# A change to a kernel

A Trainium2 kernel in raw Bass. Each change is traced through the code before it is run; then its result is given, and at the end why.

## The inputs

From the reference program:

~~~python
kernel_name = 'mk_dlrm_tower_d1_rec_r8_7f6306'
~~~

The reference program's inputs, by name, type and shape:

~~~text
r_dense_features: float32 [512, 128]
ids: int32 [512, 26]
tbl_0: float32 [125000, 128]
tbl_1: float32 [1000, 128]
tbl_2: float32 [12500, 128]
tbl_3: float32 [12500, 128]
tbl_4: float32 [12500, 128]
tbl_5: float32 [1250, 128]
tbl_6: float32 [1000, 128]
tbl_7: float32 [12500, 128]
tbl_8: float32 [12500, 128]
tbl_9: float32 [1250, 128]
tbl_10: float32 [12500, 128]
tbl_11: float32 [12500, 128]
tbl_12: float32 [1250, 128]
tbl_13: float32 [12500, 128]
tbl_14: float32 [1000, 128]
tbl_15: float32 [1250, 128]
tbl_16: float32 [1250, 128]
tbl_17: float32 [1250, 128]
tbl_18: float32 [1000, 128]
tbl_19: float32 [1000, 128]
tbl_20: float32 [1000, 128]
tbl_21: float32 [1000, 128]
tbl_22: float32 [1000, 128]
tbl_23: float32 [1250, 128]
tbl_24: float32 [1250, 128]
tbl_25: float32 [1250, 128]
W_top1: float32 [607, 512]
b_top1: float32 [512]
W_top2: float32 [512, 256]
b_top2: float32 [256]
W_top3: float32 [256, 1]
~~~

## The kernel

This version passes the check below.

~~~python
from contextlib import ExitStack
import concourse.bass as bass
from concourse import mybir
F32 = mybir.dt.float32
I32 = mybir.dt.int32
U32 = mybir.dt.uint32
F32R = mybir.dt.float32r
ALU = mybir.AluOpType
ACT = mybir.ActivationFunctionType
P = 128
B = 512
D = 128
F = 26
N = F + 1
TILES = B // P
H1, H2 = 512, 256
QUAD = 32
QUADS = P // QUAD
BLOCKS = P // QUADS
CHUNKS = 6
REPEAT = 2
ROWS = N + REPEAT
FIRST_SLOT = [6, 12, 18, 0]
LATE_SLOT = 24
TABLE_ROWS = [125000, 1000, 12500, 12500, 12500, 1250, 1000, 12500, 12500, 1250, 12500, 12500, 1250,
              12500, 1000, 1250, 1250, 1250, 1000, 1000, 1000, 1000, 1000, 1250, 1250, 1250]
LOOKED_UP = 11
TP = 125
SPREAD = 112
by_size = sorted(range(F), key=lambda f: TABLE_ROWS[f])
LOOKUPS = by_size[:LOOKED_UP]
GATHERED = by_size[LOOKED_UP:]
SLOT_TABLE = [None] + GATHERED + LOOKUPS
TURNED = 1 + len(GATHERED)
NBLK = [TABLE_ROWS[f] // TP for f in LOOKUPS]
MAX_BLOCKS = max(NBLK)
SIZES = sorted(set(NBLK))
RAW = 3
PARTS = 2
HOT = 16
SUMS = 4
FIRST_HOT = [sum(NBLK[:j]) for j in range(LOOKED_UP)]
assert all(TABLE_ROWS[f] % TP == 0 for f in LOOKUPS)
PER_GROUP = 4
GROUPS = [list(range(a, min(a + PER_GROUP, TURNED))) for a in range(0, TURNED, PER_GROUP)]
NG = len(GROUPS)
TURNS = [(t, g) for t in range(TILES) for g in range(NG)]
QUARTERS = H1 // P
KEEP = 2
IDS_PARTS = [(0, 1), (1, 4), (4, LOOKED_UP)]
WEIGHTS_AFTER = 6
LOOK_TURNS = [(step, n) for n in range(LOOKED_UP) for step in ("look", "turn")]
TENSOR_STEPS = LOOK_TURNS + [
    ("turn", 11), ("products", 0), ("turn", 12), ("products", 1), ("layer1", 0), ("turn", 13), ("products", 2),
    ("turn", 14), ("layer2", 0), ("layer1", 1), ("turn", 15), ("layer3", 0), ("products", 3), ("layer2", 1),
    ("layer1", 2), ("layer3", 1), ("layer2", 2), ("layer1", 3), ("layer3", 2), ("layer2", 3), ("layer3", 3),
]
VECTOR_STEPS = [
    ("turn", 11), ("weights", 0), ("products", 0), ("turn", 12), ("products", 1), ("turn", 13), ("turn", 14),
    ("products", 2), ("turn", 15), ("layer3", 0), ("products", 3), ("layer3", 1), ("layer3", 2), ("layer3", 3),
]
SCALAR_STEPS = [
    ("products", 0), ("extra", 3), ("products", 1), ("layer1", 0), ("products", 2), ("layer2", 0), ("layer1", 1),
    ("products", 3), ("layer2", 1), ("layer1", 2), ("layer2", 2), ("layer1", 3), ("layer2", 3),
]
def product_rows():
    where = {}
    for q in range(QUADS):
        for c in range(CHUNKS):
            late = q == QUADS - 1 and c < N - LATE_SLOT
            m = LATE_SLOT + c if late else FIRST_SLOT[q] + c
            for n in range(m):
                where[c, QUAD * q + n] = (n, m)
            if late:
                for n in range(c):
                    where[c, QUAD * q + N + n] = (n, c)
    assert sorted(where.values()) == [(n, m) for n in range(N) for m in range(n + 1, N)]
    return where
def dlrm_tower(nc, dense, idx_rows, ids_look, tables, w1, w2, small, out):
    with ExitStack() as ctx:
        def sb(name, shape, dt=F32):
            return ctx.enter_context(nc.sbuf_tensor(name, shape, dt))
        def psum(name, shape):
            return ctx.enter_context(nc.psum_tensor(name, shape, F32))
        def sem(name):
            return ctx.enter_context(nc.semaphore(name))
        idx = sb("idx", [P, TILES, F], I32)
        dense_rows = sb("dense_rows", [P, TILES, D])
        vecs = sb("vecs", [P, KEEP, TURNED - 1, D])
        vecs_t = sb("vecs_t", [P, TILES, P, ROWS])
        dense_t = sb("dense_t", [P, TILES, P])
        ident = sb("ident", [P, P])
        w1_sb = sb("w1_sb", [P, 2 + CHUNKS, H1])
        w_dense = sb("w_dense", [P, H1])
        w2_sb = sb("w2_sb", [P, H1 // P, H2])
        small_sb = sb("small_sb", [P, 8])
        b1_col, b2_col, w3_col = small_sb[:, 0:4], small_sb[:, 4:6], small_sb[:, 6:8]
        prods = sb("prods", [P, 2, CHUNKS, P])
        h1 = sb("h1", [P, 2, H1 // P, P])
        h2 = sb("h2", [P, 2, H2 // P, P])
        y_sb = sb("y_sb", [1, B])
        ids_all = sb("ids_all", [P, LOOKED_UP, B], I32)
        row_of = sb("row_of", [P, len(SIZES), MAX_BLOCKS])
        table = sb("table", [P, RAW, MAX_BLOCKS, D])
        table_hi = sb("table_hi", [P, PARTS, MAX_BLOCKS, D], F32R)
        table_lo = sb("table_lo", [P, PARTS, MAX_BLOCKS, D], F32R)
        one_hot = sb("one_hot", [P, HOT, B], F32R)
        turned = [psum(f"turned{i}", [P, PER_GROUP, P]) for i in range(2)]
        gram = [psum(f"gram{i}", [P, BLOCKS, QUAD]) for i in range(2)]
        looked_up = [g[:, h * BLOCKS // 2:(h + 1) * BLOCKS // 2, :].rearrange("p b s -> p (b s)")
                     for h in range(2) for g in gram]
        h1_ps = psum("h1_ps", [P, H1 // P, P])
        h2_ps = psum("h2_ps", [P, H1 // P, P])
        idx_in = sem("idx_in")
        dense_in = sem("dense_in")
        w_in = sem("w_in")
        ids_in = [sem(f"ids_in{i}") for i in range(len(IDS_PARTS))]
        table_in = [sem(f"table_in{i}") for i in range(RAW)]
        rows_ok = sem("rows_ok")
        hi_ok = sem("hi_ok")
        lo_ok = sem("lo_ok")
        hot_ok = sem("hot_ok")
        hot_used = sem("hot_used")
        look_out = sem("look_out")
        gathered = [[sem(f"gathered{t}_{g}") for g in range(NG)] for t in range(TILES)]
        ident_zero = sem("ident_zero")
        ident_ok = sem("ident_ok")
        prods_zero = sem("prods_zero")
        w_dense_ok = sem("w_dense_ok")
        turned_ok = sem("turned_ok")
        slots_act = sem("slots_act")
        slots_dve = sem("slots_dve")
        extra_out = sem("extra_out")
        gram_ok = sem("gram_ok")
        prods_dve = sem("prods_dve")
        prods_act = sem("prods_act")
        h1_ok = sem("h1_ok")
        h1_out = sem("h1_out")
        h2_ok = sem("h2_ok")
        h2_out = sem("h2_out")
        y_ok = sem("y_ok")
        y_out = sem("y_out")
        stored = sem("stored")
        BY_ENGINE = 2 * (QUADS + 1)
        def looked(j):
            return FIRST_HOT[j] + NBLK[j]
        def turn_is_out(engine, n):
            if n < LOOKED_UP:
                engine.wait_ge(slots_act, n + 1)
            else:
                engine.wait_ge(slots_dve, n + 1 - LOOKED_UP)
        def load_table(engine, j):
            f = LOOKUPS[j]
            rows = tables[f].rearrange("(p c) d -> p c d", p=TP)
            if j >= RAW:
                engine.wait_ge(lo_ok, j - RAW + 1)
            for a, b in [(0, SPREAD), (SPREAD, TP)]:
                engine.dma_start(table[a:b, j % RAW, 0:NBLK[j], :], rows[a:b]).then_inc(table_in[j % RAW], 16)
        def copy_slots(engine, copy, done, n):
            t, g = TURNS[n]
            engine.wait_ge(turned_ok, n + 1)
            slots = GROUPS[g]
            copy(vecs_t[:, t, :, slots[0]:slots[-1] + 1].rearrange("d r s -> d s r"),
                 turned[n % 2][:, 0:len(slots), :]).then_inc(done, 1)
        def copy_products(engine, copy, done, t, quads):
            engine.wait_ge(gram_ok, t + 1)
            if t >= 2:
                engine.wait_ge(h1_ok, t - 1)
            for i, q in enumerate(quads):
                src = gram[t % 2][QUAD * q:QUAD * (q + 1), :, :]
                for k in [3, 0, 1, 2]:
                    copy(prods[QUAD * k:QUAD * k + ROWS, t % 2, :, q::QUADS],
                         src[0:ROWS, :, FIRST_SLOT[k]:FIRST_SLOT[k] + CHUNKS]
                         .rearrange("p b c -> p c b")).then_inc(done, 1)
                engine.wait_ge(done, BY_ENGINE * t + (QUADS + 1) * i + 1)
                copy(prods[QUAD * 3:QUAD * 3 + N, t % 2, 0:N - LATE_SLOT, q::QUADS],
                     src[0:N, :, LATE_SLOT:N].rearrange("p b c -> p c b")).then_inc(done, 1)
        block = ctx.enter_context(nc.Block())
        @block.sync
        def _(sp):
            def load_ids(i):
                a, b = IDS_PARTS[i]
                sp.dma_start(ids_all[:, a:b, :].rearrange("p j b -> p (j b)"),
                             ids_look[0:1, a * B:b * B].to_broadcast([P, (b - a) * B])).then_inc(ids_in[i], 16)
            sp.dma_start(idx[:], idx_rows).then_inc(idx_in, 16)
            load_ids(0)
            sp.dma_start(dense_rows[:], dense).then_inc(dense_in, 16)
            load_table(sp, 1)
            load_ids(1)
            load_table(sp, 2)
            load_ids(2)
            for j in range(3, LOOKED_UP):
                load_table(sp, j)
                if j == WEIGHTS_AFTER:
                    sp.dma_start(w1_sb[:], w1).then_inc(w_in, 16)
                    sp.dma_start(w2_sb[:], w2).then_inc(w_in, 16)
                    sp.dma_start(small_sb[:], small).then_inc(w_in, 16)
            sp.wait_ge(y_out, TILES)
            sp.dma_start(out.rearrange("b o -> o b"), y_sb[:]).then_inc(stored, 16)
            sp.wait_ge(stored, 16)
        @block.gpsimd
        def _(pool):
            def gather(t, g):
                if t >= KEEP:
                    pool.wait_ge(turned_ok, NG * (t - KEEP) + g + 1)
                for s in GROUPS[g]:
                    if s:
                        f = SLOT_TABLE[s]
                        nc.gpsimd.indirect_dma_start(
                            out=vecs[:, t % KEEP, s - 1, :], out_offset=None, in_=tables[f],
                            in_offset=bass.IndirectOffsetOnAxis(
                                ap=idx[:, t, f:f + 1].bitcast(U32), axis=0),
                        ).then_inc(gathered[t][g], 16)
            for i, nb in enumerate(SIZES):
                nc.gpsimd.iota(row_of[:, i, 0:nb], pattern=[[1, nb]], base=0, channel_multiplier=nb,
                               allow_small_or_imprecise_dtypes=True).then_inc(rows_ok, 1)
            nc.gpsimd.memset(ident[:], 0.0).then_inc(ident_zero, 1)
            pool.wait_ge(ident_zero, 1)
            nc.gpsimd.affine_select(out=ident[:], in_=ident[:], compare_op=ALU.not_equal, fill=1.0, base=0,
                                    pattern=[[-1, P]], channel_multiplier=1).then_inc(ident_ok, 1)
            pool.wait_ge(idx_in, 16)
            for t, g in TURNS:
                gather(t, g)
        @block.tensor
        def _(pe):
            def mlp1(t):
                pe.wait_ge(prods_dve, BY_ENGINE * (t + 1))
                pe.wait_ge(prods_act, BY_ENGINE * (t + 1))
                if t == 0:
                    pe.wait_ge(w_in, 48)
                    pe.wait_ge(w_dense_ok, 1)
                if t >= 1:
                    pe.wait_ge(h1_out, QUARTERS * t)
                for o in range(QUARTERS):
                    cols = slice(o * P, (o + 1) * P)
                    nc.tensor.matmul(h1_ps[:, o, :], w_dense[:, cols], dense_t[:, t, :], start=True, stop=False)
                    for c in range(CHUNKS):
                        mm = nc.tensor.matmul(h1_ps[:, o, :], w1_sb[:, 2 + c, cols], prods[:, t % 2, c, :],
                                              start=False, stop=(c == CHUNKS - 1))
                mm.then_inc(h1_ok, 1)
            def mlp2(t):
                pe.wait_ge(h1_out, QUARTERS * (t + 1))
                if t >= 1:
                    pe.wait_ge(y_out, t)
                for o in range(H2 // P):
                    for c in range(H1 // P):
                        mm = nc.tensor.matmul(h2_ps[:, o, :], w2_sb[:, c, o * P:(o + 1) * P], h1[:, t % 2, c, :],
                                              start=(c == 0), stop=(c == H1 // P - 1))
                mm.then_inc(h2_ok, 1)
            def mlp3(t):
                pe.wait_ge(h2_out, 2 * (t + 1))
                for c in range(H2 // P):
                    mm = nc.tensor.matmul(h2_ps[0:1, 3, :], w3_col[:, c:c + 1], h2[:, t % 2, c, :],
                                          start=(c == 0), stop=(c == H2 // P - 1))
                mm.then_inc(y_ok, 1)
            def turn(n):
                t, g = TURNS[n]
                slots = GROUPS[g]
                pe.wait_ge(gathered[t][g], 16 * sum(s > 0 for s in slots))
                if n >= 2:
                    turn_is_out(pe, n - 2)
                for i, s in enumerate(slots):
                    mm = nc.tensor.transpose(turned[n % 2][:, i, :],
                                             vecs[:, t % KEEP, s - 1, :] if s else dense_rows[:, t, :], ident[:])
                mm.then_inc(turned_ok, 1)
            def look_up(j):
                if j >= SUMS:
                    pe.wait_ge(look_out, j - SUMS + 1)
                pe.wait_ge(hi_ok, j + 1)
                for c in range(NBLK[j]):
                    k = FIRST_HOT[j] + c
                    pe.wait_ge(hot_ok, k + 1)
                    nc.tensor.matmul(looked_up[j % SUMS], table_hi[0:TP, j % PARTS, c, :], one_hot[0:TP, k % HOT, :],
                                     start=(c == 0), stop=False)
                pe.wait_ge(lo_ok, j + 1)
                for c in range(NBLK[j]):
                    k = FIRST_HOT[j] + c
                    nc.tensor.matmul(looked_up[j % SUMS], table_lo[0:TP, j % PARTS, c, :], one_hot[0:TP, k % HOT, :],
                                     start=False, stop=(c == NBLK[j] - 1)).then_inc(hot_used, 1)
            def products(t):
                turn_is_out(pe, min(NG * (t + 1), LOOKED_UP) - 1)
                turn_is_out(pe, NG * (t + 1) - 1)
                pe.wait_ge(extra_out, 2 * (t + 1))
                if t == 0:
                    pe.wait_ge(look_out, LOOKED_UP)
                if t >= 2:
                    pe.wait_ge(prods_dve, BY_ENGINE * (t - 1))
                    pe.wait_ge(prods_act, BY_ENGINE * (t - 1))
                for blk in range(BLOCKS):
                    for q in range(QUADS):
                        x = vecs_t[:, t, QUADS * blk + q, :]
                        mm = nc.tensor.matmul(gram[t % 2][QUAD * q:QUAD * q + ROWS, blk, 0:N], x[:, 0:ROWS],
                                              x[:, 0:N], start=True, stop=True)
                mm.then_inc(gram_ok, 1)
            pe.wait_ge(ident_ok, 1)
            pe.wait_ge(dense_in, 16)
            for step, i in TENSOR_STEPS:
                if step == "turn":
                    turn(i)
                elif step == "look":
                    look_up(i)
                elif step == "products":
                    products(i)
                elif step == "layer1":
                    mlp1(i)
                elif step == "layer2":
                    mlp2(i)
                else:
                    mlp3(i)
        @block.vector
        def _(dve):
            def copy_y(t):
                dve.wait_ge(y_ok, t + 1)
                nc.vector.tensor_copy(y_sb[:, t * P:(t + 1) * P], h2_ps[0:1, 3, :]).then_inc(y_out, 1)
            def make_one_hot(j):
                if j == 0:
                    dve.wait_ge(rows_ok, len(SIZES))
                for i, (a, b) in enumerate(IDS_PARTS):
                    if j == a:
                        dve.wait_ge(ids_in[i], 16)
                for c in range(NBLK[j]):
                    k = FIRST_HOT[j] + c
                    if k >= HOT:
                        dve.wait_ge(hot_used, k - HOT + 1)
                    at = row_of[0:TP, SIZES.index(NBLK[j]), c:c + 1]
                    nc.vector.tensor_scalar(one_hot[0:TP, k % HOT, :], ids_all[0:TP, j, :], at, None,
                                            ALU.is_equal).then_inc(hot_ok, 1)
            def split_table(j):
                dve.wait_ge(hi_ok, j + 1)
                if j >= PARTS:
                    dve.wait_ge(hot_used, looked(j - PARTS))
                nc.vector.tensor_tensor(table_lo[0:TP, j % PARTS, 0:NBLK[j], :], table[0:TP, j % RAW, 0:NBLK[j], :],
                                        table_hi[0:TP, j % PARTS, 0:NBLK[j], :].bitcast(F32),
                                        ALU.subtract).then_inc(lo_ok, 1)
            nc.vector.memset(prods[:], 0.0).then_inc(prods_zero, 1)
            for j in range(LOOKED_UP):
                make_one_hot(j)
                split_table(j)
            dve.wait_ge(prods_zero, 1)
            for step, i in VECTOR_STEPS:
                if step == "turn":
                    copy_slots(dve, nc.vector.tensor_copy, slots_dve, i)
                elif step == "products":
                    copy_products(dve, nc.vector.tensor_copy, prods_dve, i, [0, 1])
                elif step == "weights":
                    dve.wait_ge(w_in, 48)
                    nc.vector.tensor_tensor(w_dense[:], w1_sb[:, 0, :], w1_sb[:, 1, :], ALU.add)\
                        .then_inc(w_dense_ok, 1)
                else:
                    copy_y(i)
        @block.scalar
        def _(act):
            def relu1(t):
                if t == 0:
                    act.wait_ge(w_in, 48)
                if t >= 2:
                    act.wait_ge(h2_ok, t - 1)
                act.wait_ge(h1_ok, t + 1)
                for o in range(H1 // P):
                    nc.scalar.activation(h1[:, t % 2, o, :], h1_ps[:, o, :], ACT.Relu,
                                         bias=b1_col[:, o:o + 1]).then_inc(h1_out, 1)
            def relu2(t):
                if t >= 2:
                    act.wait_ge(y_ok, t - 1)
                act.wait_ge(h2_ok, t + 1)
                for o in range(H2 // P):
                    nc.scalar.activation(h2[:, t % 2, o, :], h2_ps[:, o, :], ACT.Relu,
                                         bias=b2_col[:, o:o + 1]).then_inc(h2_out, 1)
            def table_hi_part(j):
                act.wait_ge(table_in[j % RAW], 32 * (j // RAW + 1))
                if j >= PARTS:
                    act.wait_ge(hot_used, looked(j - PARTS))
                nc.scalar.copy(table_hi[0:TP, j % PARTS, 0:NBLK[j], :], table[0:TP, j % RAW, 0:NBLK[j], :])\
                    .then_inc(hi_ok, 1)
            def slots_of_lookup(j):
                act.wait_ge(hot_used, looked(j))
                nc.scalar.copy(vecs_t[:, :, :, TURNED + j],
                               looked_up[j % SUMS].rearrange("p (t r) -> p t r", t=TILES)).then_inc(look_out, 1)
            def extra_copies(t):
                turn_is_out(act, NG * t)
                nc.scalar.copy(dense_t[:, t, :], vecs_t[:, t, :, 0]).then_inc(extra_out, 1)
                nc.scalar.copy(vecs_t[:, t, :, N:ROWS], vecs_t[:, t, :, 0:REPEAT]).then_inc(extra_out, 1)
            load_table(act, 0)
            for j in range(PARTS):
                table_hi_part(j)
            for j in range(LOOKED_UP):
                slots_of_lookup(j)
                if j + PARTS < LOOKED_UP:
                    table_hi_part(j + PARTS)
                copy_slots(act, nc.scalar.copy, slots_act, j)
                if j % NG == 0:
                    extra_copies(j // NG)
            act.wait_ge(prods_zero, 1)
            for step, t in SCALAR_STEPS:
                if step == "extra":
                    extra_copies(t)
                elif step == "products":
                    copy_products(act, nc.scalar.copy, prods_act, t, [2, 3])
                elif step == "layer1":
                    relu1(t)
                else:
                    relu2(t)
def kernel(**inputs):
    import numpy as np
    import concourse.bacc as bacc
    from concourse.bass_utils import run_bass_kernel_spmd
    nc = bacc.Bacc("TRN2", target_bir_lowering=False, num_devices=1)
    arrays = {}
    def given(name, a):
        a = np.ascontiguousarray(a)
        arrays[name] = a
        return nc.dram_tensor(name, a.shape, mybir.dt.from_np(a.dtype), kind="ExternalInput").ap()
    w = np.asarray(inputs["W_top1"])
    w1 = np.zeros((P, 2 + CHUNKS, H1), w.dtype)
    w1[:, 0] = w[0:D]
    w1[:, 1] = w[w.shape[0] - D:]
    number = {}
    for n in range(N):
        for m in range(n + 1, N):
            number[n, m] = len(number)
    feature = [0] + [1 + f for f in SLOT_TABLE[1:]]
    for (c, p), pair in product_rows().items():
        w1[p, 2 + c] = w[D + number[tuple(sorted(feature[s] for s in pair))]]
    w2 = np.asarray(inputs["W_top2"]).reshape(H1 // P, P, H2).transpose(1, 0, 2)
    cols = [np.asarray(inputs[k]).reshape(-1, P).T for k in ("b_top1", "b_top2", "W_top3")]
    ids = np.asarray(inputs["ids"])
    dense = given("dense", np.asarray(inputs["r_dense_features"]).reshape(TILES, P, D).transpose(1, 0, 2))
    idx_rows = given("idx_rows", ids.reshape(TILES, P, F).transpose(1, 0, 2))
    ids_look = given("ids_look", ids.T[LOOKUPS].reshape(1, LOOKED_UP * B))
    tables = [given(f"tbl_{f}", inputs[f"tbl_{f}"]) for f in range(F)]
    w1 = given("w1", w1)
    w2 = given("w2", w2)
    small = given("small", np.concatenate(cols, axis=1))
    out = nc.dram_tensor("y", (B, 1), F32, kind="ExternalOutput").ap()
    dlrm_tower(nc, dense, idx_rows, ids_look, tables, w1, w2, small, out)
    r = run_bass_kernel_spmd(nc, [arrays], core_ids=[0])
    return r.results[0]["y"]
~~~

## The check

Each version is built for the chip and then run in the instruction-level simulator with its race detector on. The run must end, and the outputs must be finite and agree with the reference within bounds. A version can fail by a data race, a semaphore race, a deadlock, NaN or inf, wrong values, a read of memory that it has not written, or a refusal by the build. The simulator fills memory that was never written with NaN and refuses most reads of bytes that still belong to an earlier tile.

## Change 1, to the kernel above

~~~diff
--- before.py
+++ after.py
@@ -24,7 +24,7 @@
 LATE_SLOT = 24
 TABLE_ROWS = [125000, 1000, 12500, 12500, 12500, 1250, 1000, 12500, 12500, 1250, 12500, 12500, 1250,
               12500, 1000, 1250, 1250, 1250, 1000, 1000, 1000, 1000, 1000, 1250, 1250, 1250]
-LOOKED_UP = 11
+LOOKED_UP = 10
 TP = 125
 SPREAD = 112
 by_size = sorted(range(F), key=lambda f: TABLE_ROWS[f])
@@ -38,30 +38,38 @@
 RAW = 3
 PARTS = 2
 HOT = 16
+BY_SCALAR = 2
+PER_COMPARE = 4
 SUMS = 4
 FIRST_HOT = [sum(NBLK[:j]) for j in range(LOOKED_UP)]
+BY_VECTOR = [n - BY_SCALAR for n in NBLK]
 assert all(TABLE_ROWS[f] % TP == 0 for f in LOOKUPS)
 PER_GROUP = 4
-GROUPS = [list(range(a, min(a + PER_GROUP, TURNED))) for a in range(0, TURNED, PER_GROUP)]
+GROUPS = [[0, 1, 2, 3], [4, 5, 6, 7], [8, 9, 10], [11, 12, 13], [14, 15, 16]]
 NG = len(GROUPS)
 TURNS = [(t, g) for t in range(TILES) for g in range(NG)]
 QUARTERS = H1 // P
+HALVES = 2
+HALF = BLOCKS // HALVES
+PAIRS = P // 2
 KEEP = 2
 IDS_PARTS = [(0, 1), (1, 4), (4, LOOKED_UP)]
 WEIGHTS_AFTER = 6
 LOOK_TURNS = [(step, n) for n in range(LOOKED_UP) for step in ("look", "turn")]
 TENSOR_STEPS = LOOK_TURNS + [
-    ("turn", 11), ("products", 0), ("turn", 12), ("products", 1), ("layer1", 0), ("turn", 13), ("products", 2),
-    ("turn", 14), ("layer2", 0), ("layer1", 1), ("turn", 15), ("layer3", 0), ("products", 3), ("layer2", 1),
-    ("layer1", 2), ("layer3", 1), ("layer2", 2), ("layer1", 3), ("layer3", 2), ("layer2", 3), ("layer3", 3),
+    ("products", 0), ("turn", 10), ("products", 1), ("turn", 11), ("layer1", 0), ("turn", 12), ("turn", 13),
+    ("turn", 14), ("products", 2), ("layer1", 1), ("layer2", 0), ("turn", 15), ("layer3", 0), ("layer1", 2),
+    ("turn", 16), ("layer2", 1), ("turn", 17), ("layer3", 1), ("turn", 18), ("turn", 19), ("products", 3),
+    ("layer2", 2), ("layer3", 2), ("layer1", 3), ("layer2", 3), ("layer3", 3),
 ]
 VECTOR_STEPS = [
-    ("turn", 11), ("weights", 0), ("products", 0), ("turn", 12), ("products", 1), ("turn", 13), ("turn", 14),
-    ("products", 2), ("turn", 15), ("layer3", 0), ("products", 3), ("layer3", 1), ("layer3", 2), ("layer3", 3),
+    ("weights", 0), ("products", 0), ("turn", 10), ("products", 1), ("turn", 11), ("turn", 12), ("turn", 13),
+    ("turn", 14), ("products", 2), ("turn", 15), ("layer3", 0), ("turn", 16), ("turn", 17), ("layer3", 1),
+    ("turn", 18), ("turn", 19), ("products", 3), ("layer3", 2), ("layer3", 3),
 ]
 SCALAR_STEPS = [
-    ("products", 0), ("extra", 3), ("products", 1), ("layer1", 0), ("products", 2), ("layer2", 0), ("layer1", 1),
-    ("products", 3), ("layer2", 1), ("layer1", 2), ("layer2", 2), ("layer1", 3), ("layer2", 3),
+    ("products", 0), ("products", 1), ("layer1", 0), ("products", 2), ("layer1", 1), ("layer2", 0),
+    ("layer1", 2), ("layer2", 1), ("products", 3), ("layer2", 2), ("layer1", 3), ("layer2", 3),
 ]
 def product_rows():
     where = {}
@@ -87,30 +95,33 @@
         idx = sb("idx", [P, TILES, F], I32)
         dense_rows = sb("dense_rows", [P, TILES, D])
         vecs = sb("vecs", [P, KEEP, TURNED - 1, D])
-        vecs_t = sb("vecs_t", [P, TILES, P, ROWS])
+        vecs_t = sb("vecs_t", [P, TILES, PAIRS, ROWS, 2])
         dense_t = sb("dense_t", [P, TILES, P])
         ident = sb("ident", [P, P])
         w1_sb = sb("w1_sb", [P, 2 + CHUNKS, H1])
-        w_dense = sb("w_dense", [P, H1])
         w2_sb = sb("w2_sb", [P, H1 // P, H2])
         small_sb = sb("small_sb", [P, 8])
         b1_col, b2_col, w3_col = small_sb[:, 0:4], small_sb[:, 4:6], small_sb[:, 6:8]
         prods = sb("prods", [P, 2, CHUNKS, P])
         h1 = sb("h1", [P, 2, H1 // P, P])
         h2 = sb("h2", [P, 2, H2 // P, P])
-        y_sb = sb("y_sb", [1, B])
         ids_all = sb("ids_all", [P, LOOKED_UP, B], I32)
         row_of = sb("row_of", [P, len(SIZES), MAX_BLOCKS])
         table = sb("table", [P, RAW, MAX_BLOCKS, D])
         table_hi = sb("table_hi", [P, PARTS, MAX_BLOCKS, D], F32R)
         table_lo = sb("table_lo", [P, PARTS, MAX_BLOCKS, D], F32R)
         one_hot = sb("one_hot", [P, HOT, B], F32R)
+        distance = sb("distance", [P, BY_SCALAR, B])
+        one = sb("one", [P, 1])
+        warm = sb("warm", [P, 1])
+        y_sb = distance[0:1, 0, :]
         turned = [psum(f"turned{i}", [P, PER_GROUP, P]) for i in range(2)]
-        gram = [psum(f"gram{i}", [P, BLOCKS, QUAD]) for i in range(2)]
-        looked_up = [g[:, h * BLOCKS // 2:(h + 1) * BLOCKS // 2, :].rearrange("p b s -> p (b s)")
-                     for h in range(2) for g in gram]
+        gram = [psum(f"gram{i}", [P, HALVES, 512]) for i in range(2)]
+        gram_cols = [g[:, :, 0:N * HALF].rearrange("p h (m b) -> p h m b", b=HALF) for g in gram]
+        looked_up = [g[:, h, :] for h in range(HALVES) for g in gram]
         h1_ps = psum("h1_ps", [P, H1 // P, P])
         h2_ps = psum("h2_ps", [P, H1 // P, P])
+        rows_ps = h2_ps[:, 2, 0:len(SIZES) * MAX_BLOCKS].rearrange("p (i c) -> p i c", c=MAX_BLOCKS)
         idx_in = sem("idx_in")
         dense_in = sem("dense_in")
         w_in = sem("w_in")
@@ -119,7 +130,11 @@
         rows_ok = sem("rows_ok")
         hi_ok = sem("hi_ok")
         lo_ok = sem("lo_ok")
-        hot_ok = sem("hot_ok")
+        rows_ps_ok = sem("rows_ps_ok")
+        one_ok = sem("one_ok")
+        hot_dve = sem("hot_dve")
+        hot_act = sem("hot_act")
+        distance_ok = sem("distance_ok")
         hot_used = sem("hot_used")
         look_out = sem("look_out")
         gathered = [[sem(f"gathered{t}_{g}") for g in range(NG)] for t in range(TILES)]
@@ -130,7 +145,6 @@
         turned_ok = sem("turned_ok")
         slots_act = sem("slots_act")
         slots_dve = sem("slots_dve")
-        extra_out = sem("extra_out")
         gram_ok = sem("gram_ok")
         prods_dve = sem("prods_dve")
         prods_act = sem("prods_act")
@@ -144,11 +158,13 @@
         BY_ENGINE = 2 * (QUADS + 1)
         def looked(j):
             return FIRST_HOT[j] + NBLK[j]
+        def outs(first, n):
+            return sum(3 if i % NG == 0 else 1 for i in range(first, n + 1))
         def turn_is_out(engine, n):
             if n < LOOKED_UP:
-                engine.wait_ge(slots_act, n + 1)
+                engine.wait_ge(slots_act, outs(0, n))
             else:
-                engine.wait_ge(slots_dve, n + 1 - LOOKED_UP)
+                engine.wait_ge(slots_dve, outs(LOOKED_UP, n))
         def load_table(engine, j):
             f = LOOKUPS[j]
             rows = tables[f].rearrange("(p c) d -> p c d", p=TP)
@@ -160,21 +176,26 @@
             t, g = TURNS[n]
             engine.wait_ge(turned_ok, n + 1)
             slots = GROUPS[g]
-            copy(vecs_t[:, t, :, slots[0]:slots[-1] + 1].rearrange("d r s -> d s r"),
-                 turned[n % 2][:, 0:len(slots), :]).then_inc(done, 1)
+            src = turned[n % 2][:].rearrange("d s (r x) -> d s r x", x=2)
+            if g == 0:
+                copy(dense_t[:, t, :], turned[n % 2][:, 0, :]).then_inc(done, 1)
+                copy(vecs_t[:, t, :, N:ROWS, :].rearrange("d r s x -> d s r x"), src[:, 0:REPEAT]).then_inc(done, 1)
+            copy(vecs_t[:, t, :, slots[0]:slots[-1] + 1, :].rearrange("d r s x -> d s r x"),
+                 src[:, 0:len(slots)]).then_inc(done, 1)
         def copy_products(engine, copy, done, t, quads):
             engine.wait_ge(gram_ok, t + 1)
             if t >= 2:
                 engine.wait_ge(h1_ok, t - 1)
             for i, q in enumerate(quads):
-                src = gram[t % 2][QUAD * q:QUAD * (q + 1), :, :]
+                src = gram_cols[t % 2][QUAD * q:QUAD * (q + 1)]
+                dst = prods[:, t % 2, :, QUAD * q:QUAD * (q + 1)].rearrange("p c (h b) -> p c h b", h=HALVES)
                 for k in [3, 0, 1, 2]:
-                    copy(prods[QUAD * k:QUAD * k + ROWS, t % 2, :, q::QUADS],
-                         src[0:ROWS, :, FIRST_SLOT[k]:FIRST_SLOT[k] + CHUNKS]
-                         .rearrange("p b c -> p c b")).then_inc(done, 1)
+                    copy(dst[QUAD * k:QUAD * k + ROWS],
+                         src[0:ROWS, :, FIRST_SLOT[k]:FIRST_SLOT[k] + CHUNKS, :]
+                         .rearrange("p h c b -> p c h b")).then_inc(done, 1)
                 engine.wait_ge(done, BY_ENGINE * t + (QUADS + 1) * i + 1)
-                copy(prods[QUAD * 3:QUAD * 3 + N, t % 2, 0:N - LATE_SLOT, q::QUADS],
-                     src[0:N, :, LATE_SLOT:N].rearrange("p b c -> p c b")).then_inc(done, 1)
+                copy(dst[QUAD * 3:QUAD * 3 + N, 0:N - LATE_SLOT],
+                     src[0:N, :, LATE_SLOT:N, :].rearrange("p h c b -> p c h b")).then_inc(done, 1)
         block = ctx.enter_context(nc.Block())
         @block.sync
         def _(sp):
@@ -196,7 +217,7 @@
                     sp.dma_start(w2_sb[:], w2).then_inc(w_in, 16)
                     sp.dma_start(small_sb[:], small).then_inc(w_in, 16)
             sp.wait_ge(y_out, TILES)
-            sp.dma_start(out.rearrange("b o -> o b"), y_sb[:]).then_inc(stored, 16)
+            sp.dma_start(out.rearrange("b o -> o b"), y_sb).then_inc(stored, 16)
             sp.wait_ge(stored, 16)
         @block.gpsimd
         def _(pool):
@@ -233,7 +254,7 @@
                     pe.wait_ge(h1_out, QUARTERS * t)
                 for o in range(QUARTERS):
                     cols = slice(o * P, (o + 1) * P)
-                    nc.tensor.matmul(h1_ps[:, o, :], w_dense[:, cols], dense_t[:, t, :], start=True, stop=False)
+                    nc.tensor.matmul(h1_ps[:, o, :], w1_sb[:, 0, cols], dense_t[:, t, :], start=True, stop=False)
                     for c in range(CHUNKS):
                         mm = nc.tensor.matmul(h1_ps[:, o, :], w1_sb[:, 2 + c, cols], prods[:, t % 2, c, :],
                                               start=False, stop=(c == CHUNKS - 1))
@@ -269,7 +290,10 @@
                 pe.wait_ge(hi_ok, j + 1)
                 for c in range(NBLK[j]):
                     k = FIRST_HOT[j] + c
-                    pe.wait_ge(hot_ok, k + 1)
+                    if c < BY_VECTOR[j]:
+                        pe.wait_ge(hot_dve, sum(BY_VECTOR[:j]) + c + 1)
+                    else:
+                        pe.wait_ge(hot_act, BY_SCALAR * j + c - BY_VECTOR[j] + 1)
                     nc.tensor.matmul(looked_up[j % SUMS], table_hi[0:TP, j % PARTS, c, :], one_hot[0:TP, k % HOT, :],
                                      start=(c == 0), stop=False)
                 pe.wait_ge(lo_ok, j + 1)
@@ -280,7 +304,6 @@
             def products(t):
                 turn_is_out(pe, min(NG * (t + 1), LOOKED_UP) - 1)
                 turn_is_out(pe, NG * (t + 1) - 1)
-                pe.wait_ge(extra_out, 2 * (t + 1))
                 if t == 0:
                     pe.wait_ge(look_out, LOOKED_UP)
                 if t >= 2:
@@ -288,9 +311,11 @@
                     pe.wait_ge(prods_act, BY_ENGINE * (t - 1))
                 for blk in range(BLOCKS):
                     for q in range(QUADS):
-                        x = vecs_t[:, t, QUADS * blk + q, :]
-                        mm = nc.tensor.matmul(gram[t % 2][QUAD * q:QUAD * q + ROWS, blk, 0:N], x[:, 0:ROWS],
-                                              x[:, 0:N], start=True, stop=True)
+                        r = QUAD * q + blk
+                        x = vecs_t[:, t, r // 2, :, r % 2]
+                        mm = nc.tensor.matmul(
+                            gram_cols[t % 2][QUAD * q:QUAD * q + ROWS, blk // HALF, :, blk % HALF],
+                            x[:, 0:ROWS], x[:, 0:N], start=True, stop=True)
                 mm.then_inc(gram_ok, 1)
             pe.wait_ge(ident_ok, 1)
             pe.wait_ge(dense_in, 16)
@@ -313,18 +338,20 @@
                 dve.wait_ge(y_ok, t + 1)
                 nc.vector.tensor_copy(y_sb[:, t * P:(t + 1) * P], h2_ps[0:1, 3, :]).then_inc(y_out, 1)
             def make_one_hot(j):
-                if j == 0:
-                    dve.wait_ge(rows_ok, len(SIZES))
                 for i, (a, b) in enumerate(IDS_PARTS):
                     if j == a:
                         dve.wait_ge(ids_in[i], 16)
-                for c in range(NBLK[j]):
+                c = 0
+                while c < BY_VECTOR[j]:
                     k = FIRST_HOT[j] + c
-                    if k >= HOT:
-                        dve.wait_ge(hot_used, k - HOT + 1)
-                    at = row_of[0:TP, SIZES.index(NBLK[j]), c:c + 1]
-                    nc.vector.tensor_scalar(one_hot[0:TP, k % HOT, :], ids_all[0:TP, j, :], at, None,
-                                            ALU.is_equal).then_inc(hot_ok, 1)
+                    n = min(PER_COMPARE, BY_VECTOR[j] - c, HOT - k % HOT)
+                    if k + n > HOT:
+                        dve.wait_ge(hot_used, k + n - HOT)
+                    nc.vector.tensor_tensor(
+                        one_hot[0:TP, k % HOT:k % HOT + n, :], ids_all[0:TP, j:j + 1, :].to_broadcast([TP, n, B]),
+                        rows_ps[0:TP, SIZES.index(NBLK[j]), c:c + n].unsqueeze(2).to_broadcast([TP, n, B]),
+                        ALU.is_equal).then_inc(hot_dve, n)
+                    c += n
             def split_table(j):
                 dve.wait_ge(hi_ok, j + 1)
                 if j >= PARTS:
@@ -332,7 +359,11 @@
                 nc.vector.tensor_tensor(table_lo[0:TP, j % PARTS, 0:NBLK[j], :], table[0:TP, j % RAW, 0:NBLK[j], :],
                                         table_hi[0:TP, j % PARTS, 0:NBLK[j], :].bitcast(F32),
                                         ALU.subtract).then_inc(lo_ok, 1)
+            nc.vector.memset(one[:], 1.0).then_inc(one_ok, 1)
+            dve.wait_ge(rows_ok, len(SIZES))
+            nc.vector.tensor_copy(rows_ps[0:TP], row_of[0:TP]).then_inc(rows_ps_ok, 1)
             nc.vector.memset(prods[:], 0.0).then_inc(prods_zero, 1)
+            dve.wait_ge(rows_ps_ok, 1)
             for j in range(LOOKED_UP):
                 make_one_hot(j)
                 split_table(j)
@@ -344,7 +375,7 @@
                     copy_products(dve, nc.vector.tensor_copy, prods_dve, i, [0, 1])
                 elif step == "weights":
                     dve.wait_ge(w_in, 48)
-                    nc.vector.tensor_tensor(w_dense[:], w1_sb[:, 0, :], w1_sb[:, 1, :], ALU.add)\
+                    nc.vector.tensor_tensor(w1_sb[:, 0, :], w1_sb[:, 0, :], w1_sb[:, 1, :], ALU.add)\
                         .then_inc(w_dense_ok, 1)
                 else:
                     copy_y(i)
@@ -374,27 +405,45 @@
                     .then_inc(hi_ok, 1)
             def slots_of_lookup(j):
                 act.wait_ge(hot_used, looked(j))
-                nc.scalar.copy(vecs_t[:, :, :, TURNED + j],
-                               looked_up[j % SUMS].rearrange("p (t r) -> p t r", t=TILES)).then_inc(look_out, 1)
-            def extra_copies(t):
-                turn_is_out(act, NG * t)
-                nc.scalar.copy(dense_t[:, t, :], vecs_t[:, t, :, 0]).then_inc(extra_out, 1)
-                nc.scalar.copy(vecs_t[:, t, :, N:ROWS], vecs_t[:, t, :, 0:REPEAT]).then_inc(extra_out, 1)
+                nc.scalar.copy(vecs_t[:, :, :, TURNED + j, :],
+                               looked_up[j % SUMS].rearrange("p (t r x) -> p t r x", t=TILES, x=2))\
+                    .then_inc(look_out, 1)
+            def make_one_hot_blocks(j):
+                if j == 0:
+                    act.wait_ge(rows_ok, len(SIZES))
+                for i, (a, b) in enumerate(IDS_PARTS):
+                    if j == a:
+                        act.wait_ge(ids_in[i], 16)
+                for i in range(BY_SCALAR):
+                    c = BY_VECTOR[j] + i
+                    if j:
+                        act.wait_ge(hot_act, BY_SCALAR * (j - 1) + i + 1)
+                    at = row_of[0:TP, SIZES.index(NBLK[j]), c:c + 1]
+                    nc.scalar.activation(distance[0:TP, i, :], ids_all[0:TP, j, :], ACT.Square, bias=at,
+                                         scale=-1.0).then_inc(distance_ok, 1)
+                for i in range(BY_SCALAR):
+                    k = FIRST_HOT[j] + BY_VECTOR[j] + i
+                    act.wait_ge(distance_ok, BY_SCALAR * j + i + 1)
+                    if k >= HOT:
+                        act.wait_ge(hot_used, k - HOT + 1)
+                    nc.scalar.activation(one_hot[0:TP, k % HOT, :], distance[0:TP, i, :], ACT.Relu, bias=one[0:TP],
+                                         scale=-1.0).then_inc(hot_act, 1)
+            act.wait_ge(one_ok, 1)
+            nc.scalar.activation(warm[:], one[:], ACT.Relu)
             load_table(act, 0)
+            make_one_hot_blocks(0)
             for j in range(PARTS):
                 table_hi_part(j)
+            make_one_hot_blocks(1)
             for j in range(LOOKED_UP):
                 slots_of_lookup(j)
                 if j + PARTS < LOOKED_UP:
                     table_hi_part(j + PARTS)
+                    make_one_hot_blocks(j + PARTS)
                 copy_slots(act, nc.scalar.copy, slots_act, j)
-                if j % NG == 0:
-                    extra_copies(j // NG)
             act.wait_ge(prods_zero, 1)
             for step, t in SCALAR_STEPS:
-                if step == "extra":
-                    extra_copies(t)
-                elif step == "products":
+                if step == "products":
                     copy_products(act, nc.scalar.copy, prods_act, t, [2, 3])
                 elif step == "layer1":
                     relu1(t)
~~~

### Trace

1. The hunks, in order.
- `LOOKED_UP` 11 to 10: `TURNED` becomes 17; shapes of `vecs`, `ids_all`; `NBLK`, `SIZES`.
- New `BY_SCALAR`, `PER_COMPARE`, `BY_VECTOR`, `HALVES`, `HALF`, `PAIRS`; five `GROUPS`; new step lists.
- SBUF: `vecs_t` gains a pair axis; `w_dense` removed; `distance`, `one`, `warm` added; `y_sb` aliases `distance`.
- PSUM: `gram` as two halves of 512, `gram_cols`, `looked_up`; `rows_ps` inside `h2_ps[:, 2, ...]`.
- Semaphores: `hot_ok` split into `hot_dve` and `hot_act`; `rows_ps_ok`, `one_ok`, `distance_ok` added; `extra_out` removed.
- `outs`, `turn_is_out`, `copy_slots`: three copies for group 0.
- `copy_products`, `products`: new sample layout.
- Store, `mlp1`, "weights": `y_sb`, in-place sum into `w1_sb[:, 0, :]`.
- `look_up`: waits on the two new semaphores.
- VectorE: wide compares, `memset` of `one`, copy `row_of` to `rows_ps`.
- ScalarE: `make_one_hot_blocks`, warm-up activation, `extra_copies` removed.

2. Constants. `TABLE_ROWS` has 1000 at indices 1, 6, 14, 18, 19, 20, 21, 22: eight tables. The ten smallest are these eight and two of 1250 rows. `NBLK` = eight 8s and two 10s, `SIZES` = [8, 10], `MAX_BLOCKS` = 10, `BY_VECTOR` = eight 6s and two 8s. `GATHERED` has 16 entries, `TURNED` = 17, and `GROUPS` covers slots 0 to 16. Lookups fill slots 17 to 26, so N = 27 slots are covered. `TURNS` has 20 entries, and the step lists name turns 0 to 19.

3. SBUF per partition, in bytes: idx 416, dense_rows 2048, vecs 16384, vecs_t 59392, dense_t 2048, ident 512, w1_sb 16384, w2_sb 4096, small_sb 32, prods 6144, h1 4096, h2 2048, ids_all 20480, row_of 80, table 15360, table_hi and table_lo 20480, one_hot 32768, distance 4096, one and warm 8. Total 206872. The Trainium skill, page "SBUF — State Buffer", gives about 208 KiB usable, 212992 bytes. About 6 KiB remain. PSUM: turned 2 banks, gram 2 × 2, h1_ps 1, h2_ps 1: eight banks, as before.

4. Who writes `row_of` before its new reader? The only writer is the GpSimd loop `nc.gpsimd.iota(row_of[:, i, 0:nb], ...)` for `i, nb in enumerate(SIZES)`. The tensor is `[P, 2, 10]`. Trip i = 0, nb = 8 writes `row_of[:, 0, 0:8]`. Trip i = 1, nb = 10 writes `row_of[:, 1, 0:10]`. Columns `row_of[:, 0, 8:10]` have no writer; no `memset` names `row_of`.

5. The readers of `row_of`. The old reader took `row_of[0:TP, SIZES.index(NBLK[j]), c:c + 1]` with c < `NBLK[j]`, always inside the written part. ScalarE's new `at` has c = 6, 7 for row 0 and c = 8, 9 for row 1, also written. The new line `nc.vector.tensor_copy(rows_ps[0:TP], row_of[0:TP])` takes the whole `[125, 2, 10]` block, including `row_of[0:125, 0, 8:10]`. Does `dve.wait_ge(rows_ok, len(SIZES))` help? It orders the copy after both iotas, but neither writes those 8 bytes per partition. The copy therefore reads memory never written, on every schedule, as VectorE's second engine instruction.

6. Where do those values go? They land in `rows_ps[0:125, 0, 8:10]`, columns 8 and 9 of `h2_ps[:, 2, :]`. The compares read `rows_ps[0:TP, 0, c:c + n]` with c + n ≤ 6 and `rows_ps[0:TP, 1, c:c + n]` with c + n ≤ 8. `mlp2` writes `h2_ps[:, 0:2, :]`, `mlp3` writes `h2_ps[0:1, 3, :]`, and `relu2` and `copy_y` read only those. The NaN fill goes no further than the copy's output; the fault is the read itself.

7. Is the wide compare legal? One input is `ids_all` in SBUF, one is `rows_ps` in PSUM. The Trainium skill, page "PSUM — Partial Sum Buffer", allows a VectorE instruction one PSUM tensor input and 4-byte writes; both hold. Whether the builder accepts the zero-step broadcast of an int32 input is not shown in the printed lines. `dve.wait_ge(rows_ps_ok, 1)` orders the same-engine read after the copy.

8. Bank sharing in `h2_ps`. The last read of `rows_ps` is in `make_one_hot(9)`. `look_up(9)` waits `hot_dve` up to 48 + 8 + 8 = 64, the final count, and `mlp2(0)` follows it on TensorE. No overlap of the two engines is left.

9. One-hot ring. j = 0: k = 0, n = 4, then k = 4, n = 2; ScalarE writes k = 6, 7. j = 2: k = 16, n = 4, wait `hot_used` ≥ 4, which frees slots 0 to 3. j = 8: `FIRST_HOT` = 64, k = 64 and 68, n = 4 each. j = 9: k = 74, slot 10, n = 4; k = 78, n = 2; k = 80, n = 2, wait `hot_used` ≥ 66. `look_up(8)` supplies 65 to 74 after `lo_ok` ≥ 9, and `split_table(8)` precedes `make_one_hot(9)`. ScalarE's k = 82, 83 wait for 67 and 68, after `slots_of_lookup(7)`; `look_up(8)` needs `hot_act` ≥ 18, issued in trip j = 6. No cycle. The `hot_dve` jumps of n end at 4, 6, 10, 12, and a wait for 5 is met by the jump to 6, the instruction that writes k = 4.

10. ScalarE one-hot values: (row − id)² is 0 on a match and at least 1 otherwise, so relu(1 − d) gives 1 or 0. Reuse of `distance[:, i]` waits `hot_act` ≥ 2(j − 1) + i + 1, the previous Relu. `y_sb` is first written by `copy_y(0)`, behind `y_ok`, which follows `look_up(9)` and its wait `hot_act` ≥ 20.

11. Removed `extra_out`. `outs(0, 4)` = 7, `outs(0, 9)` = 14, `outs(10, 14)` = 7, `outs(10, 19)` = 14. `products(t)` waits for these, which cover the repeat columns and `dense_t`. `turn(11)` waits `slots_act` ≥ 14, `turn(12)` waits `slots_dve` ≥ 3. `gather(2, g)` waits `turned_ok` ≥ g + 1. The counts agree.

12. Layout. Sample r = 32q + blk sits at `vecs_t[:, t, r // 2, :, r % 2]` and lands at `gram_cols` half blk // 16, column 16m + blk % 16, at most 431 < 512. `dst` column 32q + 16h + b equals r. `products(0)` waits `look_out` ≥ 10, which frees both `gram` tensors. The in-place weight sum waits `w_in` ≥ 48, and `mlp1(0)` waits `w_dense_ok`.

13. Tail order. TensorE's `mlp2(1)` needs `y_out` ≥ 1 from VectorE's ("layer3", 0), which needs only turn 15 and `mlp3(0)`, both earlier. `turn(19)` needs copy 17, before ("layer3", 1). `products(3)` needs copy 19, after `mlp3(1)`, already issued. ScalarE's ("products", 3) precedes `relu2(2)`, and TensorE issues `products(3)` before `mlp2(2)`. Nothing blocks.

14. Weighing. Space, counts, ring waits and layout close. One fault is certain on every schedule and comes near the start: the copy of `row_of[0:TP]` reads columns 8 and 9 of row 0, which no iota writes. The values reach no output, so a pass remains possible if the read goes unflagged, and a NaN report is the other alternative. The forecast is a failure by a read of unwritten memory.

Verdict before the run: it reads memory that it has not written, or goes out of bounds (chance of passing: 14 in 100).

### Result

The version read memory that it had not written, or went out of bounds.

~~~text
RuntimeError: Attempt to read data for sbuf tensor row_of (id: 19) accessed memory that's partially uninitialized
~~~

## Trying a fix

Steps 4 and 5 found this fault. The message names `row_of`, partially uninitialized: `nc.vector.tensor_copy(rows_ps[0:TP], row_of[0:TP])` takes both rows of 10 columns, while the iota for `nb` = 8 leaves columns 8 and 9 unwritten. Widening that writer to `MAX_BLOCKS` keeps one copy and all semaphore counts.

~~~diff
--- before.py
+++ after.py
@@ -234,5 +234,5 @@
                         ).then_inc(gathered[t][g], 16)
             for i, nb in enumerate(SIZES):
-                nc.gpsimd.iota(row_of[:, i, 0:nb], pattern=[[1, nb]], base=0, channel_multiplier=nb,
+                nc.gpsimd.iota(row_of[:, i, :], pattern=[[1, MAX_BLOCKS]], base=0, channel_multiplier=nb,
                                allow_small_or_imprecise_dtypes=True).then_inc(rows_ok, 1)
             nc.gpsimd.memset(ident[:], 0.0).then_inc(ident_zero, 1)
~~~

Both iotas now write all 10 columns, and `rows_ok` still reaches 2 before the copy, so the whole source is written. `channel_multiplier=nb` keeps every used value; the two added columns are finite and unread by the compares. No space or count changes. The remaining risk is a later fault hidden by the early stop, perhaps in the broadcast compare, the one-hot ring or the new sample layout. Those traced cleanly, so a pass is likely. Chance of passing: 84 in 100.

The patched version passed the check.

The run confirms that the read of `row_of[0:TP]` now meets only written memory and that no later fault shows in the simulator; the patched version was not run on a chip. The patch removes exactly the read that the message reports: the padding gets a writer ahead of `rows_ok`, with no added wait. It only quiets the check, because the compares never read the padding and every output value is the same with or without it. It gives up no overlap in the code and no part of the change, only two more columns written per partition by the first iota. No other printed place needs the same repair.

## Why change 1 failed

The rule comes from the message: a read like this one, a VectorE copy's read of an SBUF tensor, is refused when any part of its range has not been written before it. By the code this holds here even though nothing uses those values. A semaphore wait on the writers fills nothing.

The kernel before the change left the same padding unwritten. It was protected by its read `row_of[0:TP, SIZES.index(NBLK[j]), c:c + 1]`, with `c` below `NBLK[j]`.

By the code only the checker objects, since the stray values reach no output.

The trace in hindsight. The forecast before the first run was right. Steps 4 and 5 decided it, by setting the iota ranges against the whole-block copy, and both hold. The sum 206872, the `hot_dve` final count 64 and the `outs` values 7, 14, 7, 14 recount as given.

The result settles the doubt of step 14: the read itself is flagged. Step 7 left open whether the builder accepts the broadcast int32 input; the build went through, and the patched version keeps that compare. Its pass also agrees with steps 3 and 8 to 13, as far as the build and the simulator test them.

To carry over. When a change adds a copy of a whole tensor whose rows are filled to different lengths (here `0:nb` inside `MAX_BLOCKS`), compare the copy's source range with each writer's range; a semaphore wait on the writers does not cover the padding.
